# A change to a kernel

A Trainium2 kernel in raw Bass for eight cores. Each change is traced through the code before it is run; then its result is given, and at the end why.

## The inputs

From the reference program:

~~~python
kernel_name = 'mk_recurrent_d1_jaxref_1024_8ab2b6'
def setup_inputs(seed: int = 0):
    np.random.seed(seed)
    _w = jnp.asarray
    def _L0_attn_setup():
        import jax, jax.numpy as jnp
        import numpy as np
        D_MODEL = 1024
        NUM_HEADS = 16
        D_K = D_MODEL // NUM_HEADS
        ROPE_THETA = 10000.0
        def _apply_rope(t):
            S, dk = (t.shape[-2], t.shape[-1])
            inv_freq = 1.0 / ROPE_THETA ** (jnp.arange(0, dk, 2) / dk)
            angles = jnp.outer(jnp.arange(S), inv_freq)
            cos = jnp.repeat(jnp.cos(angles), 2, axis=-1).astype(t.dtype)
            sin = jnp.repeat(jnp.sin(angles), 2, axis=-1).astype(t.dtype)
            t_even = t[..., 0::2]
            t_odd = t[..., 1::2]
            t_rot = jnp.stack([-t_odd, t_even], axis=-1).reshape(t.shape)
            return t * cos + t_rot * sin
        key = jax.random.key(seed)
        kx, kq, kk, kv, ko = jax.random.split(key, 5)
        B, S = (4, 2048)
        std = (2.0 / (D_MODEL + D_MODEL)) ** 0.5
        def w(k):
            return jax.random.truncated_normal(k, -3.0, 3.0, (D_MODEL, D_MODEL), jnp.float32) * std
        return {'x': jax.random.normal(kx, (B, S, D_MODEL), jnp.float32), 'Wq': w(kq), 'Wk': w(kk), 'Wv': w(kv), 'Wo': w(ko)}
    _L0_attn_in = _L0_attn_setup()
    def _L0_ffn_setup():
        import jax, jax.numpy as jnp
        import numpy as np
        B, S, H, F, G = (8, 2048, 1024, 4096, 128)
        EPS = 1e-05
        def _dequant(q, scales, g):
            K, N = q.shape
            w = (q.astype(jnp.float32) - 128.0).reshape(K // g, g, N) * scales[:, None, :]
            return w.reshape(K, N)
        key = jax.random.key(seed)
        ks = jax.random.split(key, 8)
        x = jax.random.normal(ks[0], (B, S, H), dtype=jnp.float32)
        ln_gamma = jnp.ones((H,), jnp.float32)
        ln_beta = jnp.zeros((H,), jnp.float32)
        fc1_q = jax.random.randint(ks[1], (H, F), 0, 256, dtype=jnp.int32)
        fc2_q = jax.random.randint(ks[2], (F, H), 0, 256, dtype=jnp.int32)
        fc1_scales = jax.random.uniform(ks[3], (H // G, F), jnp.float32) * 0.02 + 0.001
        fc2_scales = jax.random.uniform(ks[4], (F // G, H), jnp.float32) * 0.02 + 0.001
        fc1_bias = jax.random.normal(ks[5], (F,), jnp.float32) * 0.02
        fc2_bias = jax.random.normal(ks[6], (H,), jnp.float32) * 0.02
        return {'x': x, 'ln_gamma': ln_gamma, 'ln_beta': ln_beta, 'fc1_q': fc1_q, 'fc1_scales': fc1_scales, 'fc1_bias': fc1_bias, 'fc2_q': fc2_q, 'fc2_scales': fc2_scales, 'fc2_bias': fc2_bias}
    _L0_ffn_in = _L0_ffn_setup()
    _d = {
        "L0_attn_x": _L0_attn_in["x"],
        "L0_attn_Wq": _L0_attn_in["Wq"],
        "L0_attn_Wk": _L0_attn_in["Wk"],
        "L0_attn_Wv": _L0_attn_in["Wv"],
        "L0_attn_Wo": _L0_attn_in["Wo"],
        "L0_ffn_ln_gamma": _L0_ffn_in["ln_gamma"],
        "L0_ffn_ln_beta": _L0_ffn_in["ln_beta"],
        "L0_ffn_fc1_q": _L0_ffn_in["fc1_q"],
        "L0_ffn_fc1_scales": _L0_ffn_in["fc1_scales"],
        "L0_ffn_fc1_bias": _L0_ffn_in["fc1_bias"],
        "L0_ffn_fc2_q": _L0_ffn_in["fc2_q"],
        "L0_ffn_fc2_scales": _L0_ffn_in["fc2_scales"],
        "L0_ffn_fc2_bias": _L0_ffn_in["fc2_bias"],
    }
    _x0 = _d["L0_attn_x"]
    _d["L0_attn_x"] = jax.random.normal(jax.random.fold_in(jax.random.key(seed), 1), (8, 2048, 1024), dtype=_x0.dtype)
    del _x0
    return _d
~~~

## The kernel

This version passes the check below. Parts that the changes do not touch are left out, as marked.

~~~python
import numpy as np
import ml_dtypes
from contextlib import ExitStack
import concourse.bass as bass
import concourse.mybir as mybir
from concourse.bass_utils import run_bass_kernel_spmd
F32 = mybir.dt.float32
BF16 = mybir.dt.bfloat16
I32 = mybir.dt.int32
AF = mybir.ActivationFunctionType
ALU = mybir.AluOpType
AX = mybir.AxisListType
S = 2048
D = 1024
H = 16
DK = 64
F = 4096
NT = S // 128
NCH = D // 128
NFC = F // 128
NP = H // 2
EPS = 1e-5
LN8 = float(np.log(0.125))
BASE = 16896
TOP = 229344
class Eng:
    def __init__(self, sem):
        self.sem = sem
        self.n = 0
        self.items = []
        self.seen = {}
    def do(self, fn):
        self.items.append(fn)
    def tick(self, fn):
        self.n += 1
        self.items.append(lambda e: fn(e).then_inc(self.sem, 1))
        return (self.sem, self.n)
    def wait(self, *toks):
        for tok in toks:
            if tok is None:
                continue
            sem, v = tok
            if self.seen.get(sem.num, 0) >= v:
                continue
            self.seen[sem.num] = v
            self.items.append(lambda e, sem=sem, v=v: e.wait_ge(sem, v))
    def dma(self, slot, out, in_):
        slot.n += 16
        self.items.append(lambda e: e.dma_start(out=out, in_=in_).then_inc(slot.sem, 16))
        return (slot.sem, slot.n)
class Slot:
    def __init__(self, sem):
        self.sem = sem
        self.n = 0
def fap(t, dims, offset=0):
    return bass.AP(t, offset, [[t.shape[1], 128]] + [list(d) for d in dims])
def build_nc():
    nc = bass.Bass("TRN2", target_bir_lowering=False)
    nc.sbuf_base = TOP
    x_d = nc.dram_tensor("x", [S, D], F32, kind="ExternalInput")
    wq_d = nc.dram_tensor("wq", [NP * 128, D], F32, kind="ExternalInput")
    wk_d = nc.dram_tensor("wk", [NP * 128, D], F32, kind="ExternalInput")
    wv_d = nc.dram_tensor("wv", [D, D], F32, kind="ExternalInput")
    wo_d = nc.dram_tensor("wo", [D, D], F32, kind="ExternalInput")
    gam_d = nc.dram_tensor("ln_gamma", [128, NCH], F32, kind="ExternalInput")
    bet_d = nc.dram_tensor("ln_beta", [128, NCH], F32, kind="ExternalInput")
    q1_d = nc.dram_tensor("fc1_q", [NFC * 128, D], I32, kind="ExternalInput")
    s1_d = nc.dram_tensor("fc1_scales", [NFC, D], F32, kind="ExternalInput")
    b1_d = nc.dram_tensor("fc1_bias", [128, NFC], F32, kind="ExternalInput")
    q2_d = nc.dram_tensor("fc2_q", [F, D], I32, kind="ExternalInput")
    s2_d = nc.dram_tensor("fc2_scales", [NFC, D], F32, kind="ExternalInput")
    b2_d = nc.dram_tensor("fc2_bias", [D], F32, kind="ExternalInput")
    ths_d = nc.dram_tensor("ths", [128, S], F32, kind="ExternalInput")
    thc_d = nc.dram_tensor("thc", [128, S], F32, kind="ExternalInput")
    idn_d = nc.dram_tensor("ident", [128, 128], F32, kind="ExternalInput")
    msk_d = nc.dram_tensor("cmask", [128, 128], F32, kind="ExternalInput")
    out_d = nc.dram_tensor("out", [S, D], F32, kind="ExternalOutput")
    y_d = nc.dram_tensor("y_spill", [8 * 128, NFC * 256], BF16, kind="Internal")
    w1_d = nc.dram_tensor("w1_deq", [NFC * 128, D], BF16, kind="Internal")
    w2_d = nc.dram_tensor("w2_deq", [F, D], BF16, kind="Internal")
    l_d = nc.dram_tensor("l_rows", [32 * 4, 512], F32, kind="Internal")
    r_d = nc.dram_tensor("r_rows", [32 * 2, 512], F32, kind="Internal")
    g2_d = nc.dram_tensor("g2_row", [16, 128], F32, kind="Internal")
    def at(name, cols, dt, off):
        return nc.alloc_sbuf_tensor_at(name, [128, cols], dt, offset=off).ap().tensor
    pos = [BASE]
    def const(name, cols, dt, size):
        off = pos[0]
        pos[0] += (cols * size + 31) // 32 * 32
        return at(name, cols, dt, off)
# ... lines 91 to 97 left out
    ones32 = const("ones32", 32, BF16, 2)
# ... lines 99 to 112 left out
    lr = [const(f"lr{i}", 16, F32, 4) for i in range(3)]
    rr = [const(f"rr{i}", 16, F32, 4) for i in range(3)]
    def region(size):
        off = pos[0]
        pos[0] += size
        assert pos[0] <= TOP, pos[0]
        return off
    RA, RB, RC = region(32768), region(32768), region(32768)
    RD = region(16384)
    RE = region(20480)
    RF = region(12288)
    RG = region(18432)
    RH = region(8192)
    RI = region(8192)
    RK = region(20480)
    xn = at("xn", NCH * S, BF16, RA)
    v_tm = at("v_tm", NT * D, BF16, RB)
    o_fm = at("o_fm", NP * S, BF16, RC)
# ... lines 131 to 134 left out
    pbuf = [at(f"pb{i}", 1024, BF16, RF + 2048 * i) for i in range(6)]
    sol = [at(f"sol{i}", 1024, F32, RG + 4096 * i) for i in range(3)]
    rrep = [at(f"rrep{i}", 512, F32, RG + 12288 + 2048 * i) for i in range(3)]
    wqk = [[at(f"wqk{i}{j}", 1024, BF16, RH + 4096 * i + 2048 * j) for j in range(2)] for i in range(2)]
    cos_t = at("cos_t", S, BF16, RI)
    sin_t = at("sin_t", S, BF16, RI + 4096)
# ... lines 141 to 145 left out
    wv = at("wv_sb", NCH * D, BF16, RC)
    ths = at("ths_sb", S, F32, RG)
    thc = at("thc_sb", S, F32, RG + 8192)
# ... lines 149 to 158 left out
    with ExitStack() as es:
        def sem(name):
            return es.enter_context(nc.semaphore(name))
        PE, VE, SC, GP, SP = (Eng(sem(n)) for n in ("cPE", "cVE", "cSC", "cGP", "cSP"))
        def slot(name):
            return Slot(sem(name))
        ps = [es.enter_context(nc.psum_tensor(f"ps{i}", [128, 1024], F32)) for i in range(4)]
        fb = [ps[3][:, 0:512], ps[3][:, 512:1024]]
# ... lines 167 to 169 left out
        sl_wv = [slot(f"sWV{i}") for i in range(NCH)]
        sl_w = [slot(f"sW{i}") for i in range(2)]
        sl_sw = [slot(f"sSW{i}") for i in range(2)]
        sl_l = [slot(f"sL{i}") for i in range(3)]
        sl_lr = [slot(f"sLR{i}") for i in range(3)]
        sl_r = [slot(f"sR{i}") for i in range(3)]
        sl_rb = [slot(f"sRB{i}") for i in range(3)]
# ... lines 177 to 186 left out
        now = [0]
        put_off = []
        def later(n, fn):
            put_off.append((now[0] + n, fn))
        def step():
            now[0] += 1
            due = [p for p in put_off if p[0] <= now[0]]
            for p in due:
                put_off.remove(p)
            for p in due:
                p[1]()
        t_c = None
# ... lines 199 to 201 left out
        GP.do(lambda e: e.memset(ones32[:], 1.0))
# ... lines 203 to 205 left out
        t_eps = GP.tick(lambda e: e.memset(eps[:], EPS))
        GP.wait(t_eps)
        GP.do(lambda e: e.memset(hsel[0:64, 0:1], 1.0))
        t_gp0 = GP.tick(lambda e: e.memset(hsel[64:128, 1:2], 1.0))
        def load_wqk(m, wait=None):
            GP.wait(wait)
            GP.dma(sl_w[m % 2], wqk[m % 2][0][:], wq_d[128 * m:128 * (m + 1), :])
            return GP.dma(sl_w[m % 2], wqk[m % 2][1][:], wk_d[128 * m:128 * (m + 1), :])
        t_wqk = {0: load_wqk(0)}
        t_x = {0: (sl_x[0].sem, 16)}
        t_xn, t_T, t_ev, t_ag, t_r1 = {}, {}, {}, {}, {}
        def load_x(t):
            if t >= 4:
                SP.wait(t_xn[t - 4])
            t_x[t] = SP.dma(sl_x[t % 4], xbuf[t % 4][:], x_d[128 * t:128 * (t + 1), :])
# ... lines 221 to 233 left out
        def norm(t):
            xb, xo = xbuf[t % 4], xnb[t % 2]
            VE.wait(t_r1[t], t_T.get(t - 2))
            t_xn[t] = VE.tick(lambda e: e.tensor_scalar(
                xo[:], xb[:], mv[:, 2 * t:2 * t + 1], r1[:, t:t + 1], ALU.subtract, ALU.mult))
        def transp(t):
            xo = xnb[t % 2]
            pt = fb[t % 2].bitcast(BF16)
            PE.wait(t_xn[t], t_idn, t_ev.get(t - 2))
            for fc in range(NCH):
                fn = (lambda fc: lambda e: e.transpose(
                    pt[:, 128 * fc:128 * (fc + 1)], xo[:, 128 * fc:128 * (fc + 1)], idn[:]))(fc)
                if fc < NCH - 1:
                    PE.do(fn)
                else:
                    t_T[t] = PE.tick(fn)
            SC.wait(t_T[t])
            t_ev[t] = SC.tick(lambda e: e.activation(
                fap(xn, [[S, NCH], [1, 128]], offset=128 * t),
                pt.rearrange("p (a b) -> p a b", b=128), AF.Copy))
        f_free = {0: None, 1: None}
        f_next = [0]
        t_raw, t_sq, t_nq, t_swap, t_rope = {}, {}, {}, {}, {}
# ... lines 257 to 259 left out
        t_nm, t_neg, t_row, t_stb, t_trn = {}, {}, {}, {}, {}
        def take_bank():
            b = f_next[0] % 2
            f_next[0] += 1
            PE.wait(f_free[b])
            return b
        def unit(m, j, tg, bank=None, free=None):
            state = {}
            def one(fc):
                if fc == 0:
                    if bank is None:
                        state["b"] = take_bank()
                        state["p"] = fb[state["b"]]
                    else:
                        PE.wait(free)
                        state["p"] = bank
                    PE.wait(t_wqk[m], t_ev[4 * tg + 3])
                p = state["p"]
                w = wqk[m % 2][j]
                fn = (lambda e: e.matmul(p, w[:, 128 * fc:128 * (fc + 1)],
                                         xn[:, S * fc + 512 * tg:S * fc + 512 * (tg + 1)],
                                         start=(fc == 0), stop=(fc == NCH - 1)))
                if fc < NCH - 1:
                    PE.do(fn)
                    return
                tok = PE.tick(fn)
                t_unit[(m, j, tg)] = tok
                VE.wait(tok, t_rope.get((m - 1, j)))
                t_raw[(m, j, tg)] = VE.tick(lambda e: e.tensor_copy(raw[j][:, 512 * tg:512 * (tg + 1)], p))
                if bank is None:
                    f_free[state["b"]] = t_raw[(m, j, tg)]
                if tg == 3:
                    swap(m, j)
                    square(m, j)
                    later(2, lambda: rope(m, j))
                    if j == 1 and m + 2 < NP:
                        t_wqk[m + 2] = load_wqk(m + 2, tok)
            return [(1.0, (lambda fc: lambda: one(fc))(fc)) for fc in range(NCH)]
        def swap(m, j):
            SP.wait(t_raw[(m, j, 3)], t_rope.get((m - 1, j)))
            for a, b in ((0, 32), (32, 0), (64, 96), (96, 64)):
                t_swap[(m, j)] = SP.dma(sl_sw[j], swp[j][a:a + 32, :], raw[j][b:b + 32, :])
        def square(m, j):
            VE.wait(t_raw[(m, j, 3)], t_sqf[0])
            t_sq[(m, j)] = VE.tick(lambda e: e.tensor_mul(sq[:], raw[j][:], raw[j][:]))
        def norm_mm(m, j):
            b = take_bank()
            PE.wait(t_sq[(m, j)], t_gp0)
            for tg in range(4):
                fn = (lambda tg: lambda e: e.matmul(
                    ps[3][32 * tg:32 * (tg + 1), 512 * b:512 * (b + 1)], hsel[:],
                    sq[:, 512 * tg:512 * (tg + 1)], start=True, stop=True,
                    tile_position=(0, 32 * tg), skip_group_check=True))(tg)
                if tg < 3:
                    PE.do(fn)
                else:
                    tok = PE.tick(fn)
            t_sqf[0] = tok
            VE.wait(tok)
            if j == 0:
                VE.wait(t_trn.get(m - 1))
            t_nm[(m, j)] = VE.tick(lambda e: e.reduce_max(nm[:, j:j + 1], fb[b], axis=AX.X))
            f_free[b] = t_nm[(m, j)]
        def bound_rows(m):
            b = take_bank()
            PE.wait(t_nm[(m, 0)], t_nm[(m, 1)], t_c)
            PE.do(lambda e: e.transpose(ps[3][0:1, 512 * b:512 * b + 128], nm[:, 0:1], idn_f[:]))
            tok = PE.tick(lambda e: e.transpose(ps[3][0:1, 512 * b + 128:512 * b + 256], nm[:, 1:2], idn_f[:]))
            t_trn[m] = tok
            VE.wait(tok)
            tok = VE.tick(lambda e: e.reduce_max(
                nm2[0:1, 0:2], ps[3][0:1, 512 * b:512 * b + 256].rearrange("p (a b) -> p a b", b=128), axis=AX.X))
            f_free[b] = tok
            VE.wait(tok)
            tok = VE.tick(lambda e: e.tensor_scalar(
                nm2[0:1, 2:3], nm2[0:1, 0:1], nm2[0:1, 1:2], 1e-18, ALU.mult, ALU.max))
            SC.wait(tok, t_gp0)
            tok = SC.tick(lambda e: e.activation(nm2[0:1, 3:4], nm2[0:1, 2:3], AF.Ln))
            SC.wait(tok)
            tok = SC.tick(lambda e: e.activation(nm2[0:1, 2:3], nm2[0:1, 3:4], AF.Exp, scale=0.5,
                                                 bias=ln8[0:1, 0:1]))
            VE.wait(tok)
            t_stb[m] = VE.tick(lambda e: e.tensor_scalar(
                stb[0:1, 0:1], nm2[0:1, 2:3], 1.0, -1.0, ALU.add, ALU.mult))
        def bound_bc(m):
            b = take_bank()
            PE.wait(t_stb[m])
            tok = PE.tick(lambda e: e.matmul(fb[b][:, 0:1], ones_row[0:1, :], stb[0:1, 0:1], start=True, stop=True))
            VE.wait(tok)
            t_neg[m] = VE.tick(lambda e: e.tensor_copy(negub[:, m:m + 1], fb[b][:, 0:1]))
            f_free[b] = t_neg[m]
        def rope(m, j):
            VE.wait(t_swap[(m, j)], t_cos)
            VE.do(lambda e: e.tensor_mul(swp[j][:], swp[j][:], sin_t[:]))
            tok = VE.tick(lambda e: e.tensor_mul(raw[j][:], raw[j][:], cos_t[:]))
            def add():
                VE.wait(tok, t_last_s.get(m - 2))
                t_rope[(m, j)] = VE.tick(lambda e: e.tensor_add(qb[m % 2][j][:], raw[j][:], swp[j][:]))
            if now[0] >= NT + 1 + 20 * (m - 1):
                add()
            else:
                later(NT + 1 + 20 * (m - 1) - now[0], add)
# ... lines 362 to 365 left out
        t_cos = None
        stats(0)
        for t in range(NT):
# ... lines 369 to 374 left out
            if t == 5:
                GP.wait(t_x[4])
                t_wv = [GP.dma(sl_wv[fc], wv[:, 1024 * fc:1024 * (fc + 1)], wv_d[128 * fc:128 * (fc + 1), :])
                        for fc in range(NCH)]
                t_wqk[1] = load_wqk(1)
# ... lines 380 to 384 left out
            if t % 4 == 3:
                tg = t // 4
                for j in range(2):
                    if tg == 0 and j == 0:
                        u_free = {0: None, 1: None}
                    for _, fn in unit(0, j, tg, bank=ps[2][:, 512 * j:512 * (j + 1)], free=u_free[j]):
                        fn()
                    u_free[j] = t_raw[(0, j, tg)]
        for b in range(2):
            f_free[b] = t_ev[NT - 2 + b]
        SC.wait(t_th)
        SC.do(lambda e: e.activation(cos_t[:], thc[:], AF.Sin))
        t_cos = SC.tick(lambda e: e.activation(sin_t[:], ths[:], AF.Sin))
        def g2_chain():
            VE.wait(t_c, t_r1[NT - 1])
            tok = VE.tick(lambda e: e.tensor_mul(g2t[:], r1[:], r1[:]))
            VE.wait(tok)
            tok = VE.tick(lambda e: e.tensor_mul(g2t[:], g2t[:], fap(mv, [[2, NT]], offset=1)))
            SC.wait(tok)
            tok = SC.tick(lambda e: e.activation(lnv[:], g2t[:], AF.Ln, bias=eps[:, 0:1]))
            SC.wait(tok)
            tok = SC.tick(lambda e: e.activation(g2t[:], lnv[:], AF.Exp, scale=-0.5))
            later(1, lambda: g2_row(tok))
            VE.do(lambda e: e.tensor_scalar_mul(b2h[:], b2h[:], 0.5))
        def g2_row(tok):
            b = take_bank()
            PE.wait(tok, t_c)
            tok = PE.tick(lambda e: e.transpose(ps[3][0:16, 512 * b:512 * b + 128], g2t[:, 0:16], idn_f[:]))
            VE.wait(tok)
            tok = VE.tick(lambda e: e.tensor_copy(g2b[0:16, :], ps[3][0:16, 512 * b:512 * b + 128]))
            f_free[b] = tok
            SP.wait(tok)
            t_row[0] = SP.dma(sl_g, g2_d[:], g2b[0:16, :])
        t_v = {}
        def v_tile(t):
            z = ps[t % 2]
            PE.wait(t_v.get(t - 2))
            for hf in range(2):
                for fc in range(NCH):
                    PE.wait(t_wv[fc])
                    fn = (lambda hf, fc: lambda e: e.matmul(
                        z[:, 512 * hf:512 * (hf + 1)], xn[:, S * fc + 128 * t:S * fc + 128 * (t + 1)],
                        wv[:, 1024 * fc + 512 * hf:1024 * fc + 512 * (hf + 1)],
                        start=(fc == 0), stop=(fc == NCH - 1)))(hf, fc)
                    if (hf, fc) == (1, NCH - 1):
                        tok = PE.tick(fn)
                    else:
                        PE.do(fn)
            VE.wait(tok)
            t_v[t] = VE.tick(lambda e: e.tensor_copy(v_tm[:, 1024 * t:1024 * (t + 1)], z[:]))
        for t in range(NT):
            step()
            v_tile(t)
            if t == 2:
                norm_mm(0, 0)
            if t == 3:
                norm_mm(0, 1)
            if t == 5:
                bound_rows(0)
            if t == 7:
                bound_bc(0)
            if t == 9:
                g2_chain()
        fill = []
        extra = {}
        for m in range(1, NP):
            end = 64 * m
            extra[end - 26] = (1.0, (lambda m: lambda: norm_mm(m, 0))(m))
            extra[end + 6] = (1.0, (lambda m: lambda: norm_mm(m, 1))(m))
            extra[end + 12] = (0.2, (lambda m: lambda: bound_rows(m))(m))
            extra[end + 20] = (0.1, (lambda m: lambda: bound_bc(m))(m))
            for j in range(2):
                for tg in range(4):
                    for k, item in enumerate(unit(m, j, tg)):
                        fill.append(item)
        units, fill = fill, []
        for k in range(max(extra) + 1):
            if k in extra:
                fill.append(extra[k])
            fill.append(units[k] if k < len(units) else (1.0, lambda: None))
        filled = [0.0]
        def fill_to(target):
            while fill and filled[0] + 0.5 * fill[0][0] <= target:
                cost, fn = fill.pop(0)
                filled[0] += cost
                fn()
        total = sum(c for c, _ in fill)
        lead = 33.0
        fill_to(lead)
# ... lines 474 to 476 left out
        def dq_load(k):
            w, c = jobs[k]
            qd, sd = ((q1_d, s1_d), (q2_d, s2_d))[w]
            if k < 2:
                SP.wait(*t_free0)
            else:
                SP.wait(t_dv[k - 2])
            SP.dma(sl_dl[k % 2], dqi[k % 2][:], qd[128 * c:128 * (c + 1), :])
            t_dl[k] = SP.dma(sl_dl[k % 2], dqs[k % 2][:], bass.AP(sd, c * D, [[0, 128], [1, D]]))
        def dq_do(k):
            w, c = jobs[k]
            VE.wait(t_dl[k], t_ds.get(k - 2))
            if k < 2:
                VE.wait(*t_free0)
            t_dv[k] = VE.tick(lambda e: e.scalar_tensor_tensor(
                dqo[k % 2][:], dqi[k % 2][:], -128.0, dqs[k % 2][:], ALU.add, ALU.mult))
            SP.wait(t_dv[k])
            t_ds[k] = SP.dma(sl_ds[k % 2], (w1_d, w2_d)[w][128 * c:128 * (c + 1), :], dqo[k % 2][:])
        t_s, t_p, t_pfree = {}, {}, {}
        t_bank = [None]
        t_sol_free = {}
        t_o = {}
        slot_of = {}
        used = [0]
        t_exp_bank = {0: None, 1: None}
        def scores(m, qg, kt):
# ... lines 503 to 508 left out
            if m == 0:
                PE.wait(t_v[NT - 2], t_v[NT - 1])
# ... lines 511 to 524 left out
            p = pbuf[u]
            SC.wait(tok, t_neg[m], t_pfree.get(u))
            tok = SC.tick(lambda e: e.activation(
                fap(p, [[512, 2], [1, n]], offset=off), fap(z, [[512, 2], [1, n]], offset=off),
                AF.Exp, bias=negub[:, m:m + 1], scale=0.125))
            t_exp_bank[half] = tok
            if kt >= 4 * qg:
                GP.wait(tok, t_msk)
                if kt == 1 and qg == 0:
                    GP.do(lambda e: e.memset(fap(p, [[512, 2], [1, 128]]), 0.0))
# ... lines 535 to 538 left out
        def values(m, qg, c):
            K = 4 * qg + 4
            for kt in (2 * c, 2 * c + 1):
                off = max(0, 128 * (kt - 4 * qg))
                p = pbuf[slot_of[(m, qg, kt)]]
                PE.wait(t_p[(m, qg, kt)])
                if kt == 0:
                    PE.wait(t_bank[0])
                for jj in range(2):
                    h = 2 * m + jj
                    PE.do((lambda jj, h, kt, p, off: lambda e: e.matmul(
                        ps[2][64 * jj:64 * (jj + 1), off:512],
                        v_tm[:, 1024 * kt + 64 * h:1024 * kt + 64 * (h + 1)],
                        p[:, 512 * jj + off:512 * (jj + 1)], start=(kt == 0), stop=(kt == K - 1),
                        tile_position=(0, 64 * jj), skip_group_check=True))(jj, h, kt, p, off))
            for jj in range(2):
                for kt in (2 * c, 2 * c + 1):
                    off = max(0, 128 * (kt - 4 * qg))
                    if qg == 0 and kt == 1:
                        off = 0
                    p = pbuf[slot_of[(m, qg, kt)]]
                    row = 32 * (2 * jj + kt % 2)
                    fn = (lambda jj, kt, p, off, row: lambda e: e.matmul(
                        ps[2][row:row + 32, 512 + off:1024], ones32[:],
                        p[:, 512 * jj + off:512 * (jj + 1)], start=(kt < 2), stop=(kt >= K - 2),
                        tile_position=(0, row), skip_group_check=True))(jj, kt, p, off, row)
                    if (jj, kt) == (1, 2 * c + 1):
                        tok = PE.tick(fn)
                    else:
                        PE.do(fn)
            for kt in (2 * c, 2 * c + 1):
                t_pfree[slot_of[(m, qg, kt)]] = tok
            if 2 * c + 2 == K:
                group_end(m, qg, tok)
        def group_end(m, qg, tok):
            g = 4 * m + qg
            i = g % 3
            VE.wait(tok, t_sol_free.get(i))
            t_ev_o = VE.tick(lambda e: e.tensor_copy(sol[i][:], ps[2][:]))
            t_bank[0] = t_ev_o
            SP.wait(t_ev_o)
            t_l = SP.dma(sl_l[i], l_d[4 * g:4 * g + 4, :],
                         bass.AP(sol[i], 512, [[32 * 1024, 4], [1, 512]]))
            def a():
                SP.wait(t_l)
                t_lr = SP.dma(sl_lr[i], fap(lr[i], [[4, 4], [1, 4]]),
                              bass.AP(l_d, 4 * g * 512, [[4, 128], [512, 4], [1, 4]]))
                later(2, lambda: b(t_lr))
            def b(t_lr):
                VE.wait(t_lr)
                tok = VE.tick(lambda e: e.tensor_add(
                    fap(rr[i], [[4, 2], [1, 4]]), fap(lr[i], [[8, 2], [1, 4]]), fap(lr[i], [[8, 2], [1, 4]], offset=4)))
                VE.wait(tok)
                tok = VE.tick(lambda e: e.reciprocal(rr[i][:, 8:16], rr[i][:, 0:8]))
                SP.wait(tok)
                t_r = SP.dma(sl_r[i], bass.AP(r_d, 2 * g * 512, [[4, 128], [512, 2], [1, 4]]),
                             fap(rr[i], [[4, 2], [1, 4]], offset=8))
                later(1, lambda: c(t_r))
            def c(t_r):
                SP.wait(t_r)
                for jj in range(2):
                    t_rb = SP.dma(sl_rb[i], rrep[i][64 * jj:64 * (jj + 1), :],
                                  bass.AP(r_d, (2 * g + jj) * 512, [[0, 64], [1, 512]]))
                later(2, lambda: d(t_rb))
            def d(t_rb):
                GP.wait(t_rb, t_ev_o)
                t_o[g] = GP.tick(lambda e: e.tensor_mul(
                    o_fm[:, S * m + 512 * qg:S * m + 512 * (qg + 1)], sol[i][:, 0:512], rrep[i][:]))
                t_sol_free[i] = t_o[g]
            later(1, a)
        kinds = []
        for m in range(NP):
            for qg in range(4):
                for c in range(2 * qg + 2):
                    kinds.append((m, qg, c, 2.1 if c == 2 * qg + 1 else 3.2 if c == 2 * qg else 3.6))
# ... lines 614 to 617 left out
        def load_g2():
            GP.wait(t_row[0], t_rope[(NP - 1, 1)])
            t_g2[0] = GP.dma(sl_gr, g2_rep[:], bass.AP(g2_d, 0, [[0, 128], [1, S]]))
        def make_h(fc):
            VE.wait(t_g2[0], t_c, t_unit[(NP - 1, 1, 3)])
            tok = VE.tick(lambda e: e.tensor_mul(xn[:, S * fc:S * (fc + 1)], xn[:, S * fc:S * (fc + 1)], g2_rep[:]))
            VE.wait(tok)
            t_h[fc] = VE.tick(lambda e: e.tensor_scalar(
                xn[:, S * fc:S * (fc + 1)], xn[:, S * fc:S * (fc + 1)], gam[:, fc:fc + 1], bet[:, fc:fc + 1],
                ALU.mult, ALU.add))
        t_w1, t_c1 = {}, {}
        def load_w1(f):
            if f < 4:
                SP.wait(t_unit[(NP - 1, 1, 3)])
            else:
                SP.wait(t_c1[f - 4])
            if f < 2:
                SP.wait(t_ds[NFC - 1], t_ds[NFC - 2])
            t_w1[f] = SP.dma(sl_w1[f % 4], w1t[f % 4][:], w1_d[128 * f:128 * (f + 1), :])
# ... lines 637 to 642 left out
        for s, (m, qg, c, w) in enumerate(kinds):
# ... lines 644 to 660 left out
            if s == ns - 20:
# ... lines 662 to 674 left out
        t_ring = {}
        n_ring = 0
        t_w2 = None
        t_wo = None
# ... lines 679 to 717 left out
        t_s_free, t_z_free, t_o_out, t_fin, t_xt, t_sd = {}, {}, {}, {}, {}, {}
        def load_y(g):
            i = g % 3
            if g == 0:
                SP.wait(t_dv[len(jobs) - 1], t_ds[len(jobs) - 1], t_ds[len(jobs) - 2])
            elif g < 3:
                SP.wait(t_c1[NFC - 1])
            else:
                SP.wait(t_z[2 * (g - 3) + 1])
            SP.wait(t_ys[NFC - 1], t_ys[NFC - 2])
            t_y[g] = SP.dma(sl_y[i], ybuf[i][:], y_d[128 * g:128 * (g + 1), :])
        def load_xt(t):
            SP.wait(t_fin.get(t - 2), t_h[NCH - 1])
            t_xt[t] = SP.dma(sl_xt[t % 2], xt[t % 2][:], x_d[128 * t:128 * (t + 1), :])
        def out_proj(t):
            z = ps[2 - 2 * (t % 2)]
            PE.wait(t_wo, t_o[31], t_s_free.get(t - 2), t_bank[0], t_ring[2], t_ring[3], t_ring[0], t_ring[1])
            for hf in range(2):
                for fc in range(NCH):
                    fn = (lambda hf, fc: lambda e: e.matmul(
                        z[:, 512 * hf:512 * (hf + 1)], o_fm[:, S * fc + 128 * t:S * fc + 128 * (t + 1)],
                        wo[:, 1024 * fc + 512 * hf:1024 * fc + 512 * (hf + 1)],
                        start=(fc == 0), stop=(fc == NCH - 1)))(hf, fc)
                    if (hf, fc) == (1, NCH - 1):
                        t_sd[t] = PE.tick(fn)
                    else:
                        PE.do(fn)
# ... lines 745 to 807 left out
_CONST_CACHE = {}
def _constants():
# ... lines 810 to 814 left out
    def wrap(a):
        a = (a + np.pi) % (2 * np.pi) - np.pi
        return np.clip(a, -3.1415925, 3.1415925).astype(np.float32)
    s = wrap(ang)
    _CONST_CACHE.update(
        ths=np.concatenate([-s, s, -s, s], axis=0),
        thc=np.tile(wrap(ang + np.pi / 2), (4, 1)),
# ... lines 822 to 831 left out
    def pairs(w):
        w = np.asarray(w, np.float32)[:, c["wperm"]].reshape(NCH, 128, NP, 128)
        return np.ascontiguousarray(w.transpose(2, 1, 0, 3).reshape(NP * 128, D))
# ... lines 835 to 856 left out
~~~

## The check

Each version is built for the chip and then run in the instruction-level simulator with its race detector on. The run must end, and the outputs must be finite and agree with the reference within bounds. A version can fail by a data race, a semaphore race, a deadlock, NaN or inf, wrong values, a read of memory that it has not written, or a refusal by the build. The simulator fills memory that was never written with NaN and refuses most reads of bytes that still belong to an earlier tile.

## Change 1, to the kernel above

~~~diff
--- before.py
+++ after.py
@@ -78,8 +78,6 @@
     y_d = nc.dram_tensor("y_spill", [8 * 128, NFC * 256], BF16, kind="Internal")
     w1_d = nc.dram_tensor("w1_deq", [NFC * 128, D], BF16, kind="Internal")
     w2_d = nc.dram_tensor("w2_deq", [F, D], BF16, kind="Internal")
-    l_d = nc.dram_tensor("l_rows", [32 * 4, 512], F32, kind="Internal")
-    r_d = nc.dram_tensor("r_rows", [32 * 2, 512], F32, kind="Internal")
     g2_d = nc.dram_tensor("g2_row", [16, 128], F32, kind="Internal")
     def at(name, cols, dt, off):
         return nc.alloc_sbuf_tensor_at(name, [128, cols], dt, offset=off).ap().tensor
@@ -95,7 +93,7 @@
     idn = const("idn", 128, BF16, 2)
     idn_f = const("idn_f", 128, F32, 4)
     msk = const("msk", 128, BF16, 2)
-    ones32 = const("ones32", 32, BF16, 2)
+    ones64 = const("ones64", 64, BF16, 2)
     hsel = const("hsel", 32, BF16, 2)
     ones_row = const("ones_row", 128, BF16, 2)
     mv = const("mv", 2 * NT, F32, 4)
@@ -110,8 +108,6 @@
     nm2 = const("nm2", 4, F32, 4)
     stb = const("stb", 2, BF16, 2)
     negub = const("negub", NP, F32, 4)
-    lr = [const(f"lr{i}", 16, F32, 4) for i in range(3)]
-    rr = [const(f"rr{i}", 16, F32, 4) for i in range(3)]
     def region(size):
         off = pos[0]
         pos[0] += size
@@ -133,8 +129,8 @@
     swp = [at(f"swp{j}", S, BF16, RE + 8192 + 4096 * j) for j in range(2)]
     sq = at("sq", S, BF16, RE + 16384)
     pbuf = [at(f"pb{i}", 1024, BF16, RF + 2048 * i) for i in range(6)]
-    sol = [at(f"sol{i}", 1024, F32, RG + 4096 * i) for i in range(3)]
-    rrep = [at(f"rrep{i}", 512, F32, RG + 12288 + 2048 * i) for i in range(3)]
+    sol = [at(f"sol{i}", 512, F32, RG + 2048 * i) for i in range(2)]
+    linv = [at(f"linv{i}", 512, F32, RG + 4096 + 2048 * i) for i in range(2)]
     wqk = [[at(f"wqk{i}{j}", 1024, BF16, RH + 4096 * i + 2048 * j) for j in range(2)] for i in range(2)]
     cos_t = at("cos_t", S, BF16, RI)
     sin_t = at("sin_t", S, BF16, RI + 4096)
@@ -143,7 +139,7 @@
     dqo = [at(f"dqo{i}", 1024, BF16, RK + 16384 + 2048 * i) for i in range(2)]
     xbuf = [at(f"xbuf{i}", D, F32, RK + 4096 * i) for i in range(4)]
     xnb = [at(f"xnb{i}", D, BF16, RK + 16384 + 2048 * i) for i in range(2)]
-    wv = at("wv_sb", NCH * D, BF16, RC)
+    wv = [at(f"wv{p}", NCH * 256, BF16, RC + 4096 * (4 + p)) for p in range(4)]
     ths = at("ths_sb", S, F32, RG)
     thc = at("thc_sb", S, F32, RG + 8192)
     g2_rep = at("g2_rep", S, BF16, RI)
@@ -167,13 +163,9 @@
         sl_c, sl_cp, sl_cm = slot("sC"), slot("sCP"), slot("sCM")
         sl_x = [slot(f"sX{i}") for i in range(4)]
         sl_th = slot("sTH")
-        sl_wv = [slot(f"sWV{i}") for i in range(NCH)]
+        sl_wv = [slot(f"sWV{i}") for i in range(4)]
         sl_w = [slot(f"sW{i}") for i in range(2)]
         sl_sw = [slot(f"sSW{i}") for i in range(2)]
-        sl_l = [slot(f"sL{i}") for i in range(3)]
-        sl_lr = [slot(f"sLR{i}") for i in range(3)]
-        sl_r = [slot(f"sR{i}") for i in range(3)]
-        sl_rb = [slot(f"sRB{i}") for i in range(3)]
         sl_dl = [slot(f"sDL{i}") for i in range(2)]
         sl_ds = [slot(f"sDS{i}") for i in range(2)]
         sl_g, sl_gr = slot("sG"), slot("sGR")
@@ -199,7 +191,7 @@
         SP.dma(sl_x[0], xbuf[0][:], x_d[0:128, :])
         t_idn = GP.dma(sl_cp, idn[:], idn_d[:])
         t_msk = GP.dma(sl_cm, msk[:], msk_d[:])
-        GP.do(lambda e: e.memset(ones32[:], 1.0))
+        GP.do(lambda e: e.memset(ones64[:], 1.0))
         GP.do(lambda e: e.memset(ones_row[:], 1.0))
         GP.do(lambda e: e.memset(hsel[:], 0.0))
         GP.do(lambda e: e.memset(ln8[:], LN8))
@@ -257,6 +249,7 @@
         t_sqf = [None]
         t_last_s = {}
         t_unit = {}
+        t_wv, t_v, t_vmm = {}, {}, {}
         t_nm, t_neg, t_row, t_stb, t_trn = {}, {}, {}, {}, {}
         def take_bank():
             b = f_next[0] % 2
@@ -291,10 +284,41 @@
                 if tg == 3:
                     swap(m, j)
                     square(m, j)
-                    later(2, lambda: rope(m, j))
+                    later(3, lambda: rope(m, j))
                     if j == 1 and m + 2 < NP:
                         t_wqk[m + 2] = load_wqk(m + 2, tok)
             return [(1.0, (lambda fc: lambda: one(fc))(fc)) for fc in range(NCH)]
+        def load_wv(p):
+            t_wv[p] = GP.dma(sl_wv[p], fap(wv[p], [[256, NCH], [1, 256]]),
+                             bass.AP(wv_d, 256 * p, [[D, 128], [128 * D, NCH], [1, 256]]))
+        def v_unit(p, t2, bank=None, free=None):
+            state = {}
+            def one(u, fc):
+                t = 2 * t2 + u
+                if (u, fc) == (0, 0):
+                    if bank is None:
+                        state["b"] = take_bank()
+                        state["p"] = fb[state["b"]]
+                    else:
+                        PE.wait(free)
+                        state["p"] = bank
+                    PE.wait(t_wv[p], t_ev[2 * t2 + 1])
+                z = state["p"]
+                fn = (lambda e: e.matmul(
+                    z[:, 256 * u:256 * (u + 1)], xn[:, S * fc + 128 * t:S * fc + 128 * (t + 1)],
+                    wv[p][:, 256 * fc:256 * (fc + 1)], start=(fc == 0), stop=(fc == NCH - 1)))
+                if (u, fc) != (1, NCH - 1):
+                    PE.do(fn)
+                    return
+                tok = PE.tick(fn)
+                t_vmm[p] = tok
+                VE.wait(tok)
+                t_v[(p, t2)] = VE.tick(lambda e: e.tensor_copy(
+                    fap(v_tm, [[D, 2], [1, 256]], offset=2 * D * t2 + 256 * p),
+                    z.rearrange("p (a b) -> p a b", b=256)))
+                if bank is None:
+                    f_free[state["b"]] = t_v[(p, t2)]
+            return [(0.5, (lambda u, fc: lambda: one(u, fc))(u, fc)) for u in range(2) for fc in range(NCH)]
         def swap(m, j):
             SP.wait(t_raw[(m, j, 3)], t_rope.get((m - 1, j)))
             for a, b in ((0, 32), (32, 0), (64, 96), (96, 64)):
@@ -355,10 +379,10 @@
             def add():
                 VE.wait(tok, t_last_s.get(m - 2))
                 t_rope[(m, j)] = VE.tick(lambda e: e.tensor_add(qb[m % 2][j][:], raw[j][:], swp[j][:]))
-            if now[0] >= NT + 1 + 20 * (m - 1):
+            if now[0] >= 4 + 20 * (m - 1):
                 add()
             else:
-                later(NT + 1 + 20 * (m - 1) - now[0], add)
+                later(4 + 20 * (m - 1) - now[0], add)
         for t in range(1, 4):
             load_x(t)
         load_c = [(idn_f, idn_d[:]), (gam, gam_d[:]), (bet, bet_d[:]), (b1, b1_d[:]),
@@ -372,11 +396,9 @@
             if t + 4 < NT:
                 load_x(t + 4)
             transp(t)
-            if t == 5:
-                GP.wait(t_x[4])
-                t_wv = [GP.dma(sl_wv[fc], wv[:, 1024 * fc:1024 * (fc + 1)], wv_d[128 * fc:128 * (fc + 1), :])
-                        for fc in range(NCH)]
-                t_wqk[1] = load_wqk(1)
+            if t == 2:
+                GP.wait(t_x[3])
+                load_wv(0)
             if t == 11:
                 for dst, src in load_c:
                     t_c = SP.dma(sl_c, dst[:], src)
@@ -384,17 +406,20 @@
                 t_th = SP.dma(sl_th, ths[:], ths_d[:])
             if t % 4 == 3:
                 tg = t // 4
-                for j in range(2):
-                    if tg == 0 and j == 0:
-                        u_free = {0: None, 1: None}
-                    for _, fn in unit(0, j, tg, bank=ps[2][:, 512 * j:512 * (j + 1)], free=u_free[j]):
+                def first_qk(j):
+                    for _, fn in unit(0, j, tg, bank=ps[2][:, 512 * j:512 * (j + 1)], free=t_raw.get((0, j, tg - 1))):
                         fn()
-                    u_free[j] = t_raw[(0, j, tg)]
-        for b in range(2):
-            f_free[b] = t_ev[NT - 2 + b]
-        SC.wait(t_th)
-        SC.do(lambda e: e.activation(cos_t[:], thc[:], AF.Sin))
-        t_cos = SC.tick(lambda e: e.activation(sin_t[:], ths[:], AF.Sin))
+                first_qk(0)
+                for k in range(2):
+                    t2 = 2 * tg + k
+                    for _, fn in v_unit(0, t2, bank=ps[k][:, 0:512], free=t_v.get((0, t2 - 2))):
+                        fn()
+                if tg == 3:
+                    for b in range(2):
+                        f_free[b] = t_ev[NT - 2 + b]
+                    norm_mm(0, 0)
+                first_qk(1)
+        t_g2t = [None]
         def g2_chain():
             VE.wait(t_c, t_r1[NT - 1])
             tok = VE.tick(lambda e: e.tensor_mul(g2t[:], r1[:], r1[:]))
@@ -404,64 +429,58 @@
             tok = SC.tick(lambda e: e.activation(lnv[:], g2t[:], AF.Ln, bias=eps[:, 0:1]))
             SC.wait(tok)
             tok = SC.tick(lambda e: e.activation(g2t[:], lnv[:], AF.Exp, scale=-0.5))
-            later(1, lambda: g2_row(tok))
+            t_g2t[0] = tok
             VE.do(lambda e: e.tensor_scalar_mul(b2h[:], b2h[:], 0.5))
-        def g2_row(tok):
+        def g2_row():
             b = take_bank()
-            PE.wait(tok, t_c)
+            PE.wait(t_g2t[0], t_c)
             tok = PE.tick(lambda e: e.transpose(ps[3][0:16, 512 * b:512 * b + 128], g2t[:, 0:16], idn_f[:]))
             VE.wait(tok)
             tok = VE.tick(lambda e: e.tensor_copy(g2b[0:16, :], ps[3][0:16, 512 * b:512 * b + 128]))
             f_free[b] = tok
             SP.wait(tok)
             t_row[0] = SP.dma(sl_g, g2_d[:], g2b[0:16, :])
-        t_v = {}
-        def v_tile(t):
-            z = ps[t % 2]
-            PE.wait(t_v.get(t - 2))
-            for hf in range(2):
-                for fc in range(NCH):
-                    PE.wait(t_wv[fc])
-                    fn = (lambda hf, fc: lambda e: e.matmul(
-                        z[:, 512 * hf:512 * (hf + 1)], xn[:, S * fc + 128 * t:S * fc + 128 * (t + 1)],
-                        wv[:, 1024 * fc + 512 * hf:1024 * fc + 512 * (hf + 1)],
-                        start=(fc == 0), stop=(fc == NCH - 1)))(hf, fc)
-                    if (hf, fc) == (1, NCH - 1):
-                        tok = PE.tick(fn)
-                    else:
-                        PE.do(fn)
-            VE.wait(tok)
-            t_v[t] = VE.tick(lambda e: e.tensor_copy(v_tm[:, 1024 * t:1024 * (t + 1)], z[:]))
-        for t in range(NT):
-            step()
-            v_tile(t)
-            if t == 2:
-                norm_mm(0, 0)
-            if t == 3:
-                norm_mm(0, 1)
-            if t == 5:
-                bound_rows(0)
-            if t == 7:
-                bound_bc(0)
-            if t == 9:
-                g2_chain()
+        g2_chain()
+        SC.wait(t_th)
+        SC.do(lambda e: e.activation(cos_t[:], thc[:], AF.Sin))
+        t_cos = SC.tick(lambda e: e.activation(sin_t[:], ths[:], AF.Sin))
+        GP.wait(t_x[NT - 1])
+        load_wv(1)
+        t_wqk[1] = load_wqk(1)
+        for p in range(2, 4):
+            load_wv(p)
+        order = [("v", 1, range(0, 4)), ("q", 1, None), ("q", 2, None), ("v", 1, range(4, 8)), ("q", 3, None), ("q", 4, None),
+                 ("v", 2, range(8)), ("q", 5, None), ("q", 6, None), ("v", 3, range(8)), ("q", 7, None)]
+        extra = [(4.0, (1.0, lambda: norm_mm(0, 1))),
+                 (9.0, (0.2, lambda: bound_rows(0))), (17.0, (0.1, lambda: bound_bc(0))),
+                 (26.0, (0.1, lambda: g2_row()))]
+        units = []
+        at_pos = 0.0
+        for what, m, part in order:
+            if what == "q":
+                extra.append((at_pos + 38, (1.0, (lambda m: lambda: norm_mm(m, 0))(m))))
+                extra.append((at_pos + 70, (1.0, (lambda m: lambda: norm_mm(m, 1))(m))))
+                extra.append((at_pos + 76, (0.2, (lambda m: lambda: bound_rows(m))(m))))
+                extra.append((at_pos + 84, (0.1, (lambda m: lambda: bound_bc(m))(m))))
+                for j in range(2):
+                    for tg in range(4):
+                        units += unit(m, j, tg)
+            else:
+                for t2 in part:
+                    units += v_unit(m, t2)
+            at_pos += 64 if what == "q" else 8 * len(part)
         fill = []
-        extra = {}
-        for m in range(1, NP):
-            end = 64 * m
-            extra[end - 26] = (1.0, (lambda m: lambda: norm_mm(m, 0))(m))
-            extra[end + 6] = (1.0, (lambda m: lambda: norm_mm(m, 1))(m))
-            extra[end + 12] = (0.2, (lambda m: lambda: bound_rows(m))(m))
-            extra[end + 20] = (0.1, (lambda m: lambda: bound_bc(m))(m))
-            for j in range(2):
-                for tg in range(4):
-                    for k, item in enumerate(unit(m, j, tg)):
-                        fill.append(item)
-        units, fill = fill, []
-        for k in range(max(extra) + 1):
-            if k in extra:
-                fill.append(extra[k])
-            fill.append(units[k] if k < len(units) else (1.0, lambda: None))
+        at_pos = 0.0
+        while units or extra:
+            if extra and (extra[0][0] <= at_pos or not units):
+                if extra[0][0] > at_pos:
+                    fill.append((1.0, lambda: None))
+                    at_pos += 1.0
+                else:
+                    fill.append(extra.pop(0)[1])
+            else:
+                fill.append(units.pop(0))
+                at_pos += fill[-1][0]
         filled = [0.0]
         def fill_to(target):
             while fill and filled[0] + 0.5 * fill[0][0] <= target:
@@ -470,6 +489,9 @@
                 fn()
         total = sum(c for c, _ in fill)
         lead = 33.0
+        fill_to(12.0)
+        for _ in range(3):
+            step()
         fill_to(lead)
         jobs = [(0, c) for c in range(NFC)] + [(1, c) for c in range(NFC)]
         t_dl, t_dv, t_ds = {}, {}, {}
@@ -493,8 +515,7 @@
             SP.wait(t_dv[k])
             t_ds[k] = SP.dma(sl_ds[k % 2], (w1_d, w2_d)[w][128 * c:128 * (c + 1), :], dqo[k % 2][:])
         t_s, t_p, t_pfree = {}, {}, {}
-        t_bank = [None]
-        t_sol_free = {}
+        t_bank = [None, None]
         t_o = {}
         slot_of = {}
         used = [0]
@@ -506,8 +527,8 @@
             z = ps[half]
             qa, ka = qb[m % 2]
             PE.wait(t_rope[(m, 0)], t_rope[(m, 1)], t_exp_bank[half])
-            if m == 0:
-                PE.wait(t_v[NT - 2], t_v[NT - 1])
+            if m == 0 and kt < 2:
+                PE.wait(t_v[(0, 6)], t_v[(0, 7)])
             for jj in range(2):
                 r = 64 * jj
                 fn = (lambda jj, r: lambda e: e.matmul(
@@ -530,87 +551,55 @@
             t_exp_bank[half] = tok
             if kt >= 4 * qg:
                 GP.wait(tok, t_msk)
-                if kt == 1 and qg == 0:
-                    GP.do(lambda e: e.memset(fap(p, [[512, 2], [1, 128]]), 0.0))
                 tok = GP.tick(lambda e: e.tensor_mul(
                     fap(p, [[512, 2], [1, 128]], offset=off), fap(p, [[512, 2], [1, 128]], offset=off),
                     fap(msk, [[0, 2], [1, 128]])))
             t_p[(m, qg, kt)] = tok
         def values(m, qg, c):
             K = 4 * qg + 4
-            for kt in (2 * c, 2 * c + 1):
-                off = max(0, 128 * (kt - 4 * qg))
-                p = pbuf[slot_of[(m, qg, kt)]]
-                PE.wait(t_p[(m, qg, kt)])
-                if kt == 0:
-                    PE.wait(t_bank[0])
-                for jj in range(2):
-                    h = 2 * m + jj
-                    PE.do((lambda jj, h, kt, p, off: lambda e: e.matmul(
-                        ps[2][64 * jj:64 * (jj + 1), off:512],
-                        v_tm[:, 1024 * kt + 64 * h:1024 * kt + 64 * (h + 1)],
-                        p[:, 512 * jj + off:512 * (jj + 1)], start=(kt == 0), stop=(kt == K - 1),
-                        tile_position=(0, 64 * jj), skip_group_check=True))(jj, h, kt, p, off))
-            for jj in range(2):
+            PE.wait(t_v[(m // 2, c)])
+            for what in range(2):
                 for kt in (2 * c, 2 * c + 1):
                     off = max(0, 128 * (kt - 4 * qg))
-                    if qg == 0 and kt == 1:
-                        off = 0
                     p = pbuf[slot_of[(m, qg, kt)]]
-                    row = 32 * (2 * jj + kt % 2)
-                    fn = (lambda jj, kt, p, off, row: lambda e: e.matmul(
-                        ps[2][row:row + 32, 512 + off:1024], ones32[:],
-                        p[:, 512 * jj + off:512 * (jj + 1)], start=(kt < 2), stop=(kt >= K - 2),
-                        tile_position=(0, row), skip_group_check=True))(jj, kt, p, off, row)
-                    if (jj, kt) == (1, 2 * c + 1):
-                        tok = PE.tick(fn)
-                    else:
-                        PE.do(fn)
+                    PE.wait(t_p[(m, qg, kt)])
+                    if kt == 0:
+                        PE.wait(t_bank[what])
+                    for jj in range(2):
+                        at_v = 1024 * kt + 64 * (2 * m + jj)
+                        w = v_tm[:, at_v:at_v + 64] if what == 0 else ones64[:]
+                        fn = (lambda what, jj, kt, p, off, w: lambda e: e.matmul(
+                            ps[2][64 * jj:64 * (jj + 1), 512 * what + off:512 * (what + 1)], w,
+                            p[:, 512 * jj + off:512 * (jj + 1)], start=(kt == 0), stop=(kt == K - 1),
+                            tile_position=(0, 64 * jj), skip_group_check=True))(what, jj, kt, p, off, w)
+                        if (what, kt, jj) == (1, 2 * c + 1, 1):
+                            tok = PE.tick(fn)
+                        else:
+                            PE.do(fn)
             for kt in (2 * c, 2 * c + 1):
                 t_pfree[slot_of[(m, qg, kt)]] = tok
             if 2 * c + 2 == K:
                 group_end(m, qg, tok)
         def group_end(m, qg, tok):
             g = 4 * m + qg
-            i = g % 3
-            VE.wait(tok, t_sol_free.get(i))
-            t_ev_o = VE.tick(lambda e: e.tensor_copy(sol[i][:], ps[2][:]))
-            t_bank[0] = t_ev_o
-            SP.wait(t_ev_o)
-            t_l = SP.dma(sl_l[i], l_d[4 * g:4 * g + 4, :],
-                         bass.AP(sol[i], 512, [[32 * 1024, 4], [1, 512]]))
-            def a():
-                SP.wait(t_l)
-                t_lr = SP.dma(sl_lr[i], fap(lr[i], [[4, 4], [1, 4]]),
-                              bass.AP(l_d, 4 * g * 512, [[4, 128], [512, 4], [1, 4]]))
-                later(2, lambda: b(t_lr))
-            def b(t_lr):
-                VE.wait(t_lr)
-                tok = VE.tick(lambda e: e.tensor_add(
-                    fap(rr[i], [[4, 2], [1, 4]]), fap(lr[i], [[8, 2], [1, 4]]), fap(lr[i], [[8, 2], [1, 4]], offset=4)))
-                VE.wait(tok)
-                tok = VE.tick(lambda e: e.reciprocal(rr[i][:, 8:16], rr[i][:, 0:8]))
-                SP.wait(tok)
-                t_r = SP.dma(sl_r[i], bass.AP(r_d, 2 * g * 512, [[4, 128], [512, 2], [1, 4]]),
-                             fap(rr[i], [[4, 2], [1, 4]], offset=8))
-                later(1, lambda: c(t_r))
-            def c(t_r):
-                SP.wait(t_r)
-                for jj in range(2):
-                    t_rb = SP.dma(sl_rb[i], rrep[i][64 * jj:64 * (jj + 1), :],
-                                  bass.AP(r_d, (2 * g + jj) * 512, [[0, 64], [1, 512]]))
-                later(2, lambda: d(t_rb))
-            def d(t_rb):
-                GP.wait(t_rb, t_ev_o)
-                t_o[g] = GP.tick(lambda e: e.tensor_mul(
-                    o_fm[:, S * m + 512 * qg:S * m + 512 * (qg + 1)], sol[i][:, 0:512], rrep[i][:]))
-                t_sol_free[i] = t_o[g]
-            later(1, a)
+            i = g % 2
+            SC.wait(tok, t_o.get(g - 2))
+            t_bank[1] = SC.tick(lambda e: e.activation(linv[i][:], ps[2][:, 512:1024], AF.Ln))
+            SC.wait(t_bank[1])
+            t_li = SC.tick(lambda e: e.activation(linv[i][:], linv[i][:], AF.Exp, scale=-1.0))
+            VE.wait(tok, t_o.get(g - 2))
+            t_bank[0] = VE.tick(lambda e: e.tensor_copy(sol[i][:], ps[2][:, 0:512]))
+            GP.wait(t_li, t_bank[0])
+            if m >= 4:
+                GP.wait(t_vmm[m - 4])
+            t_o[g] = GP.tick(lambda e: e.tensor_mul(
+                o_fm[:, S * m + 512 * qg:S * m + 512 * (qg + 1)], sol[i][:], linv[i][:]))
         kinds = []
         for m in range(NP):
             for qg in range(4):
                 for c in range(2 * qg + 2):
-                    kinds.append((m, qg, c, 2.1 if c == 2 * qg + 1 else 3.2 if c == 2 * qg else 3.6))
+                    w = 1.8 if c == 2 * qg + 1 else 3.0 if c == 2 * qg else 3.2
+                    kinds.append((m, qg, c, w + (2.0 if c == 0 else 4.0 if c == 1 else 0.0)))
         last_fill = 20 * (NP - 1) - 7
         weight = sum(k[3] for k in kinds[:last_fill])
         t_h = {}
@@ -731,7 +720,7 @@
             t_xt[t] = SP.dma(sl_xt[t % 2], xt[t % 2][:], x_d[128 * t:128 * (t + 1), :])
         def out_proj(t):
             z = ps[2 - 2 * (t % 2)]
-            PE.wait(t_wo, t_o[31], t_s_free.get(t - 2), t_bank[0], t_ring[2], t_ring[3], t_ring[0], t_ring[1])
+            PE.wait(t_wo, t_o[31], t_s_free.get(t - 2), t_bank[0], t_bank[1], t_ring[2], t_ring[3], t_ring[0], t_ring[1])
             for hf in range(2):
                 for fc in range(NCH):
                     fn = (lambda hf, fc: lambda e: e.matmul(
~~~

### Trace

1. Inventory, in diff order.
- `l_d`, `r_d`, `lr`, `rr`, `rrep` and their four semaphore families go. `ones32` becomes `ones64`.
- `sol` becomes two 512-column tiles at RG. `linv` is two tiles at RG+4096.
- `wv` becomes four 4096-byte tiles at RC+16384+4096p.
- `load_wv` and `v_unit` are new. The rope delay goes from 2 to 3 and the add threshold from `NT + 1` to 4.
- The prologue runs v part 0 in `ps[0]`/`ps[1]` and `norm_mm(0, 0)`. `g2_chain` moves before the Sin pair.
- The fill list is rebuilt from `order`, with three `step()` calls after `fill_to(12.0)`.
- `scores` waits on `t_v[(0, 6)]` and `t_v[(0, 7)]`. The GP memset goes.
- `values` sums denominators over 64 rows per head. `group_end` uses Ln/Exp on SC, a VE copy and a GP multiply.
- The weights change, and `out_proj` also waits `t_bank[1]`.

2. Constants and space. The lr/rr removal frees 6*64 = 384 bytes and `ones64` adds 64, so the regions move down by 320 bytes. `sol` and `linv` end at RG+8192 of 18432. `wv[3]` ends at RC+32768, exactly the region.

3. `load_wv`: destination [128, 8, 256] and source `[[D, 128], [128 * D, NCH], [1, 256]]` both give row 128*fc+partition, columns 256p on. The F32 to BF16 cast is issued from GP, and the Trainium skill's DMA page ties casting to that queue. Dim 0 steps one row. Each part has its own semaphore, so 16 means landed.

4. Does `wv` clash with `o_fm`? Pair m of `o_fm` covers RC+4096m, so m = 4..7 lies on wv[0..3]. `GP.wait(t_vmm[m - 4])` must name the last unit of the part at emission. Part 0 ends in the prologue and parts 1, 2, 3 precede q3, q5, q7 in `order`. Pair 7 cannot be scored before q7. The wait therefore names t2 = 7 in each case.

5. Prologue v part 0. t2 = 0 uses ps[0], t2 = 1 ps[1], t2 = 2 ps[0] with free `t_v[(0, 0)]`; t2 = 7 uses ps[1] after `t_v[(0, 5)]`. The halves u = 0 and u = 1 share a bank, but u = 0 is complete before u = 1 starts, so clearing the bits loses nothing. The copy lands at 1024*t+256p, which is heads 4p..4p+3, matching `m // 2`. Scores reuse ps[0] and ps[1] after `t_v[(0, 6)]` and `t_v[(0, 7)]`, in the first kt < 2 calls.

6. `norm_mm(0, 0)` inside the loop takes bank 0 with `f_free[0] = t_ev[14]`, set just before. `transp(15)` is already emitted. `square(0, 1)` comes later and waits `t_sqf[0]`, so single-buffered `sq` is safe. `norm_mm(0, 1)` at 4.0 precedes `square(1, 0)` at about 64.

7. Could two extras fall inside one open unit and take its own bank with a stale `f_free`? Units are 8 long, starting at multiples of 8. The first extras are 4, 9, 17, 26, in four units. For q at P they are P+38, P+70, P+76, P+84, residues 6, 6, 4, 4, in distinct units. With the next q directly after, its P+64+38 = P+102 is again separate. The list is sorted: 70, 102, 108, 116, then 134. At most one extra per unit, so the next unit returns to the bank whose copy is recorded.

8. `t_rope.get((m - 1, j))` returns None silently if rope is late. For m = 1 the three steps run rope(0, j) before q1 begins at filled 33.4; `t_cos` is set. For later m, per-pair weight is 10.8+17.2+23.6+30 = 81.6; the first 133 entries weigh 489.6+56.8 = 546.4. The fill total is 640+17.5+20 = 677.5. Assuming the left-out pacing spreads the fill by `weight`, this gives 1.18 per weight. From a j's last unit to its next overwrite is 40 cost, 34 weight. Six of the heaviest neighbours sum to 29.6, so more than three steps pass.

9. The added threshold is `4 + 20 * (m - 1)`; now is s+4 in the loop if it steps once per entry, so add is possible from s = 20(m-1), as in the old code. Tight cases: rope(3, 0) near s = 43, overwritten near s = 47; rope(5, 0) near s = 84, overwritten near s = 88. Both are recorded first.

10. Are tokens defined before lookup? `bound_bc(1)` is at 116 plus 3.6 of extras = 119.6, weight 73.4, about entry 17. Pair 1 starts at entry 20; six `pbuf` tiles suit two entries of lookahead, entry 18. The lookahead itself is in left-out lines. Part 1's second half ends near 192, before entry 50 needs c = 4. Part 3 ends near filled 592, entry 117, before 120. q7 and its bounds end by 133.

11. `values`: for `what` 0, jj writes rows 64jj of bank 0; for 1, `ones64` fills bank 1 likewise. kt = 0 has off 0 and start=True over all 512 columns; kt = 1, qg = 0 has off 128 and accumulates. Reads begin at `512 * jj + off`, exactly what Exp wrote, so the removed memset is not needed. `ones64` is memset on GP ahead of `t_gp0`, which PE awaited in `norm_mm`. The two jj tiles occupy separate quadrants, so neither start clears the other.

12. `group_end`: SC reads bank 1 while VE reads bank 0, separate banks. PE returns to bank 0 after `t_bank[0]` and bank 1 after `t_bank[1]`. The Exp waits the Ln it reads. g = 2 reuses tile 0 after `t_o[0]` on both SC and VE. GP waits `t_li` and `t_bank[0]`, and both its inputs are SBUF.

13. Does `sol`/`linv` overwrite `ths` too early? The rope VE waits `t_cos`, PE scores wait rope, and tok follows, so the Sin reads are finished.

14. Numerically exp(-ln l) is 1/l. The bound offset leaves l positive: with |q||k|/8 of some 15 to 20, the smallest l is around e^-40, still normal in fp32. All 64 rows per head hold l, so no broadcast is lost.

15. Cycles: each wait names an already emitted instruction on an in-order queue, so no loop forms. `load_wqk(2)` now precedes `load_wqk(1)` on GP, but it waits only on a prologue unit and the slots differ.

16. `g2_chain` takes `t_c` from t = 11; `g2_row` at 26 reads `t_g2t[0]`, set. `out_proj` waits both `t_bank` tokens before ps[2]. `_constants`, stats, kernel, fc2, part of scores and the main-loop pacing are partly left out.

17. Forecast: no fault is found. The riskiest access is `o_fm` for m >= 4 over live `wv`, closed by `GP.wait(t_vmm[m - 4])`; next is the `raw` overwrite, closed by the schedule count in steps 8 and 9. Remaining doubt lies in the unseen pacing lines. The version is expected to pass.

Verdict before the run: it passes the check (chance of passing: 84 in 100).

### Result

The version passed the check. It also gave the right result on a Trainium2 chip.

## Why change 1 passed

A near version failed with a data race:

~~~text
RaceCondition: Single-core race (core 0)
WRITE(raw0_72) without proper synchronization with prior op READ(raw0_72) that updates sSW0 to 16, but this WRITE only waited on sSW0 >= 0. The prior op is SDMA packets on HWDGE queue of SP (qSPDynamicHW) engines 0,1,2,3,4,5,6,7,8,9,10,11,12,13,14,15 (#23 on engine 0).
Prior Instruction I-166 :  SP DMACopy out=[dt.bfloat16@swp0_74_set:[[2048, 32], [1, 2048]]] in=[dt.bfloat16@raw0_72_set+65536:[[2048, 32], [1, 2048]]] queue=qSPDynamicHW mode=Copy oob_is_err=True cce_op=AluOpType.bypass single_packet=False ant_dge_precooked=False  update:S[sSW0]+=16
[cut]
~~~

From that version to this one (the hunks that bear on the fault; 3 others are left out):

~~~diff
--- before.py
+++ after.py
@@ -443,14 +441,21 @@
             SP.wait(tok)
             t_row[0] = SP.dma(sl_g, g2_d[:], g2b[0:16, :])
+        g2_chain()
+        SC.wait(t_th)
+        SC.do(lambda e: e.activation(cos_t[:], thc[:], AF.Sin))
+        t_cos = SC.tick(lambda e: e.activation(sin_t[:], ths[:], AF.Sin))
         GP.wait(t_x[NT - 1])
+        load_wv(1)
         t_wqk[1] = load_wqk(1)
-        for p in range(1, 4):
+        for p in range(2, 4):
             load_wv(p)
-        order = [("q", 1), ("q", 2), ("v", 1), ("q", 3), ("q", 4), ("v", 2), ("q", 5), ("q", 6), ("v", 3), ("q", 7)]
+        order = [("v", 1, range(0, 4)), ("q", 1, None), ("q", 2, None), ("v", 1, range(4, 8)), ("q", 3, None), ("q", 4, None),
+                 ("v", 2, range(8)), ("q", 5, None), ("q", 6, None), ("v", 3, range(8)), ("q", 7, None)]
         extra = [(4.0, (1.0, lambda: norm_mm(0, 1))),
-                 (9.0, (0.2, lambda: bound_rows(0))), (17.0, (0.1, lambda: bound_bc(0)))]
+                 (9.0, (0.2, lambda: bound_rows(0))), (17.0, (0.1, lambda: bound_bc(0))),
+                 (26.0, (0.1, lambda: g2_row()))]
         units = []
         at_pos = 0.0
-        for what, m in order:
+        for what, m, part in order:
             if what == "q":
                 extra.append((at_pos + 38, (1.0, (lambda m: lambda: norm_mm(m, 0))(m))))
@@ -462,7 +467,7 @@
                         units += unit(m, j, tg)
             else:
-                for t2 in range(8):
+                for t2 in part:
                     units += v_unit(m, t2)
-            at_pos += 64
+            at_pos += 64 if what == "q" else 8 * len(part)
         fill = []
         at_pos = 0.0
~~~

The tight place is `raw[0]`. `t_rope.get((m - 1, j))` silently gives None if `rope(0, 0)` has not yet been emitted when the first copy of pair 1 is. Both versions run `fill_to(12.0)`, then three `step()` calls, and `later(3, ...)` fires rope on the third.

The near version's order began with `("q", 1)`. Its eighth item came up at filled 8 (seven matmuls plus `norm_mm(0, 1)`), inside `fill_to(12.0)`. The `tensor_copy` into `raw[0]` therefore carried no rope wait, and Vector had not yet met the `t_swap` wait that rope carries. The message fits. I-166 is the first `swap` DMA (`swp0` rows 0 to 31 from offset 65536, which is row 32), the one that takes sSW0 to 16, and the write "only waited on sSW0 >= 0".

Here `("v", 1, range(0, 4))` puts 32 of V work, which writes `v_tm`, in front. With 1.4 of extras, pair 1 starts at 33.4, after the steps. Its copy then waits the rope token, and rope waits all four swap DMAs (64). `load_wv(1)` moves ahead to feed that work. The rule is from the code and message: a DMA issued on SP that reads a buffer must be awaited before a compute instruction overwrites that buffer.

The trace in hindsight. Step 8 decided it: it saw that `.get` returns None silently and that rope(0, j) is emitted before pair 1 at 33.4. One false step: step 10 puts "filled 592, entry 117"; under its own even pacing, (592 - 33)/1.18 is about 474 of weight, which is entry 114 or 115, still before 120. Steps 8, 9 and 10 rest on the left-out pacing of the main loop for later pairs, and step 14's bound size is a guess. The result settles both for the given inputs. Step 17 ranked `o_fm` over `wv` first, while the near run failed at its second-named place, `raw`.

To carry over. When background work is reordered and its waits come from a dictionary `.get` at emission time, count in emission order whether the consumer (here `rope`) is recorded before the first overwrite of its buffer, above all for the first pair, where only a few explicit `step()` calls run.
